# A change to a kernel

A Trainium2 kernel in Tile for eight cores. Each change is traced through the code before it is run; then its result is given, and at the end why.

## The inputs

From the reference program:

~~~python
kernel_name = 'mk_hybrid_d1_jaxref_r4_f223ac'
~~~

The reference program's inputs, by name, type and shape, before any split over the cores:

~~~text
L0_attn_a_hidden_states: bfloat16 [4, 512, 512]
L0_attn_a_Wq: bfloat16 [512, 512]
L0_attn_a_bq: bfloat16 [512]
L0_attn_a_Wk: bfloat16 [512, 512]
L0_attn_a_bk: bfloat16 [512]
L0_attn_a_Wv: bfloat16 [512, 512]
L0_attn_a_bv: bfloat16 [512]
L0_attn_a_Wo: bfloat16 [512, 512]
L0_attn_a_bo: bfloat16 [512]
L0_attn_a_truth_gate: bfloat16 [1]
L0_attn_a_balance_gate: bfloat16 [1]
L0_attn_a_order_gate: bfloat16 [1]
L0_attn_a_justice_gate: bfloat16 [1]
L0_attn_a_harmony_gate: bfloat16 [1]
L0_attn_b_in_proj_w: bfloat16 [1024, 512]
L0_attn_b_gate_proj_w: bfloat16 [1024, 512]
L0_attn_b_out_proj_w: bfloat16 [512, 1024]
L0_attn_b_conv_w: bfloat16 [1024, 4]
L0_attn_b_conv_b: bfloat16 [1024]
L0_attn_b_dt_w: bfloat16 [16, 64]
L0_attn_b_dt_b: bfloat16 [16]
L0_attn_b_A_log: bfloat16 [16, 64]
L0_attn_b_Bp: bfloat16 [16, 64]
L0_attn_b_Cp: bfloat16 [16, 64]
L0_attn_b_Dp: bfloat16 [16, 64]
L0_ffn_gate_w: bfloat16 [512, 1536]
L0_ffn_up_w: bfloat16 [512, 1536]
L0_ffn_down_w: bfloat16 [1536, 512]
L0_ffn_gate_scale: bfloat16 [1536]
L0_ffn_up_scale: bfloat16 [1536]
L0_ffn_down_scale: bfloat16 [512]
~~~

## The kernel

This version passes the check below.

~~~python
import numpy as np
import concourse.bass as bass
from concourse import mybir
from concourse.masks import make_identity
BF = mybir.dt.bfloat16
F32 = mybir.dt.float32
U16 = mybir.dt.uint16
AF = mybir.ActivationFunctionType
ALU = mybir.AluOpType
AX = mybir.AxisListType
PAIR = ("core_a", "core_b")
ALL8 = ("core_a", "core_b", "hbm")
A_ = "L0_attn_a_"
B_ = "L0_attn_b_"
F_ = "L0_ffn_"
def input_shard_spec():
    return {
        A_ + "hidden_states": (PAIR, None, None),
        A_ + "Wq": (PAIR, "hbm"),
        A_ + "Wk": (PAIR, "hbm"),
        A_ + "Wv": (PAIR, "hbm"),
        A_ + "Wo": (PAIR, "hbm"),
        B_ + "in_proj_w": (ALL8, None),
        B_ + "gate_proj_w": (ALL8, None),
        B_ + "out_proj_w": (None, ALL8),
        F_ + "gate_w": (PAIR, "hbm"),
        F_ + "up_w": (PAIR, "hbm"),
        F_ + "down_w": (PAIR, "hbm"),
        F_ + "down_scale": ("hbm",),
    }
def kernel(tc, ins, outs):
    nc = tc.nc
    v, s, gp, pe, sy = nc.vector, nc.scalar, nc.gpsimd, nc.tensor, nc.sync
    out = outs[0][:, :, :].flatten_outer_dims()
    x = ins[A_ + "hidden_states"]
    prev = np.zeros((8, 8), np.float32)
    for r in range(1, 8, 2):
        prev[r, r - 1] = 1.0
    prev_t = nc.inline_tensor(prev, name="prev_onehot")
    pid_sy = sy.partition_id()
    pid_pe = pe.partition_id()
    h_sy = sy.snap(pid_sy % 2)
    w_off = pe.snap((pid_pe % 2) * 1024)
    v_off = pe.snap((pid_pe % 2) * 2)
    a_off = pe.snap((pid_pe // 2) * 1024 + (pid_pe % 2) * 256)
    with tc.sbuf_pool(name="sb", bufs=1) as sb, tc.sbuf_pool(name="wk", bufs=3) as wk, tc.psum_pool(
        name="ps", bufs=2
    ) as ps:
        ap_cm = tc.sbuf_pool(name="ap", bufs=1)
        ap = ap_cm.__enter__()
        TAGS = {"s": 3, "st": 2, "g": 3}
        def bank(shape, dt=F32, tag="g"):
            return ps.tile(shape, dt, name="bk_" + tag, tag=tag, bufs=TAGS[tag])
        qkv = ("k", "q", "v")
        wraw = {}
        for n in qkv:
            wraw[n] = ap.tile([128, 256], BF, name="wraw_" + n)
        xt = [ap.tile([128, 512], BF, name=f"x{t}") for t in range(2)]
        x23 = ap.tile([128, 2, 512], BF, name="x23")
        xt = [xt[0][:], xt[1][:], x23[:, 0, :], x23[:, 1, :]]
        gates = ap.tile([128, 2], BF, name="gates")
        wraw["wo"] = ap.tile([128, 256], BF, name="wraw_wo")
        fraw = ap.tile([128, 3, 768], BF, name="fraw")
        s.dma_start(out=wraw["k"][:], in_=ins[A_ + "Wk"][:, :])
        s.dma_start(out=wraw["q"][:], in_=ins[A_ + "Wq"][:, :])
        for t in range(2):
            sy.dma_start(out=xt[t], in_=x[0, 128 * t : 128 * t + 128, :])
        sy.dma_start(out=x23[:], in_=x[0, 256:512, :].rearrange("(t p) d -> p t d", p=128))
        prm = ap.tile([4, 128], BF, name="prm")
        prmv = ap.tile([4, 128], BF, name="prmv")
        v1 = lambda n: ins[n][:].rearrange("(t p) -> t p", p=128)
        v2 = lambda n: ins[n][:, :].flatten().rearrange("(t p) -> t p", p=128)
        sy.dma_start(out=gates[:, 0:1], in_=ins[A_ + "order_gate"][:].partition_broadcast(128))
        sy.dma_start(out=gates[:, 1:2], in_=ins[A_ + "justice_gate"][:].partition_broadcast(128))
        sy.dma_start(out=prm[2:4, :], in_=v1(A_ + "bk")[bass.ds(h_sy * 2, 2), :])
        sy.dma_start(out=prm[0:2, :], in_=v1(A_ + "bq")[bass.ds(h_sy * 2, 2), :])
        sy.dma_start(out=wraw["v"][:], in_=ins[A_ + "Wv"][:, :])
        sy.dma_start(out=wraw["wo"][:], in_=ins[A_ + "Wo"][:, :])
        sy.dma_start(out=fraw[:, 1, :], in_=ins[F_ + "up_w"][:, :])
        sy.dma_start(out=fraw[:, 0, :], in_=ins[F_ + "gate_w"][:, :])
        sy.dma_start(
            out=fraw[:, 2, :].rearrange("p (t c) -> p t c", t=3),
            in_=ins[F_ + "down_w"][:, :].rearrange("(t p) c -> p t c", p=128),
        )
        sy.dma_start(out=prmv[:], in_=v1(A_ + "bv"))
        dsb = ap.tile([128, 256], BF, name="dsb")
        sy.dma_start(out=dsb[:], in_=ins[F_ + "down_scale"][:].partition_broadcast(128))
        mraw = ap.tile([128, 3, 512], BF, name="mraw")
        sy.dma_start(out=mraw[:, 0, :], in_=ins[B_ + "in_proj_w"][:, :])
        sy.dma_start(out=mraw[:, 1, :], in_=ins[B_ + "gate_proj_w"][:, :])
        sy.dma_start(
            out=mraw[:, 2, :].rearrange("p (t c) -> p t c", t=4),
            in_=ins[B_ + "out_proj_w"][:, :].rearrange("(t p) c -> p t c", p=128),
        )
        cwr = ap.tile([8, 128, 4], BF, name="cwr")
        sy.dma_start(out=cwr[:], in_=ins[B_ + "conv_w"][:, :].rearrange("(t p) k -> t p k", p=128))
        prm2 = ap.tile([72, 128], BF, name="prm2")
        sy.dma_start(out=prm2[0:8, :], in_=v1(B_ + "conv_b"))
        for i, n in enumerate(("A_log", "Bp", "Cp", "Dp", "dt_w")):
            sy.dma_start(out=prm2[8 + 8 * i : 16 + 8 * i, :], in_=v2(B_ + n))
        sy.dma_start(out=prm2[48:60, :], in_=v1(F_ + "gate_scale"))
        sy.dma_start(out=prm2[60:72, :], in_=v1(F_ + "up_scale"))
        xo = ap.tile([128, 2, 512], BF, name="xo")
        sy.dma_start(
            out=xo[:], in_=x[0, bass.ds(h_sy * 256, 256), :].rearrange("(t p) d -> p t d", p=128)
        )
        bob = ap.tile([128, 512], BF, name="bob")
        sy.dma_start(out=bob[:], in_=ins[A_ + "bo"][:].partition_broadcast(128))
        dtb0 = ap.tile([16, 1], BF, name="dtb0")
        sy.dma_start(out=dtb0[:], in_=ins[B_ + "dt_b"][:].unsqueeze(1))
        oneh = sb.tile([128, 8], F32, name="oneh")
        sy.dma_start(out=oneh[:], in_=prev_t[bass.ds(pid_sy, 1), :].to_broadcast([128, 8]))
        cc_tiles = {}
        sizes = dict(k=256, q=256, v=256, wo=256, gu=1536, dn=768, mam=1536, halo=12)
        for nm, f in sizes.items():
            cc_tiles[nm] = (ap if f == 256 else sb).tile([128, 8, f], BF, name="r_" + nm)
        cc_tiles["st"] = sb.tile([128, 8, 8], F32, name="r_st")
        cc_tiles["f0"] = sb.tile([128, 8, 512], BF, name="r_f0")
        cc_tiles["f1"] = sb.tile([128, 8, 512], BF, name="r_f1")
        cc_tiles["a0"] = cc_tiles["f0"]
        cc_tiles["a1"] = cc_tiles["f1"]
        for h in range(2):
            cc_tiles[f"g{h}"] = cc_tiles["f1"][:].rearrange("p (a r) f -> p a (r f)", a=2)[:, h, :].rearrange(
                "p (r f) -> p r f", r=8
            )
        order = list(cc_tiles)
        with tc.collective(
            replica_groups=[list(range(8))], shared_outs=[cc_tiles[n][:] for n in order if n not in ("a0", "a1", "g0", "g1")], sems=len(order)
        ) as cc, tc.manual_schedule(
            engines={
                mybir.EngineType.PE,
                mybir.EngineType.Activation,
                mybir.EngineType.DVE,
                mybir.EngineType.Pool,
            }
        ):
            sem = dict(zip(order, cc.sems))
            def share(nm, src):
                inc = cc.remote_dma_broadcast_einops(
                    cc_tiles[nm][:], src, remote_sem=sem[nm], repeat="R p f -> S p R f"
                )
                cc.wait_inc(sem[nm], inc, acquire=[cc_tiles[nm][:]])
                return cc_tiles[nm][:]
            idn = sb.tile([128, 128], BF, name="idn")
            make_identity(nc, idn[:])
            mhalf = sb.tile([128, 2], F32, name="mhalf")
            gp.memset(mhalf[:], -0.5)
            x1 = sb.tile([128, 2, 512], F32, name="x1")
            pos = x1[:, 0, :]
            gp.iota(pos, pattern=[[1, 512]], base=0, channel_multiplier=0, allow_small_or_imprecise_dtypes=True)
            warm = sb.tile([128, 1], F32, name="warm")
            v.memset(warm[:], 0.0)
            s.activation(warm[:], warm[:], AF.Exp)
            wz = sb.tile([128, 512], BF, name="wz")
            v.memset(wz[:], 0.0)
            def warm_pe(n, tag="g"):
                p = bank([128, 512], tag=tag)
                for _ in range(n):
                    pe.matmul(p[:], lhsT=wz[:, 0:128], rhs=wz[:, 0:512], start=True, stop=True)
            pz = bank([128, 512])
            pe.matmul(pz[:, 0:128], lhsT=wz[:, bass.ds(v_off, 128)], rhs=wz[:, 0:128], start=True, stop=True)
            warm_pe(5)
            mx = ap.tile([128, 8, 128], BF, name="mx")
            v.memset(mx[:], 0.0)
            VA = ap.tile([128, 4, 8, 33], BF, name="VA")
            post = ap.tile([128, 4], F32, name="post")
            gp.iota(post[:], pattern=[[128, 4]], base=0, channel_multiplier=1, allow_small_or_imprecise_dtypes=True)
            eob = ap.tile([128, 4], F32, name="eob")
            mk = ap.tile([128, 2], F32, name="mk")
            me = ap.tile([128, 2], F32, name="me")
            mk4 = ap.tile([128, 4], F32, name="mk4")
            for j in range(2):
                v.tensor_reduce(
                    mk[:, j : j + 1], idn[:].rearrange("p (a b c) -> p a b c", a=2, b=2)[:, :, j, :], op=ALU.add, axis=AX.XY
                )
                v.reduce_sum(mk4[:, 2 * j : 2 * j + 2], idn[:, 64 * j : 64 * j + 64].rearrange("p (i c) -> p i c", i=2), axis=AX.X)
                v.reduce_sum(me[:, j : j + 1], idn[:, 32 * (1 - j) : 128 : 64], axis=AX.X)
            def ln_stats(tiles):
                n = len(tiles)
                st = wk.tile([128, n, 6], F32, name="ln_st")
                ag = wk.tile([128, n, 2], F32, name="ln_ag")
                rs = wk.tile([128, n], F32, name="ln_rs")
                for i, t in enumerate(tiles):
                    v.bn_stats(st[:, i, :], t)
                    v.bn_aggr(ag[:, i, :], st[:, i, :])
                v.tensor_scalar(rs[:], ag[:, :, 1], 1e-5, None, op0=ALU.add)
                gp.tensor_tensor(rs[:], rs[:], mhalf[:, 0:n], op=ALU.pow)
                return ag, rs
            def ln_apply(dst, src, sc, i=0):
                ag, rs = sc
                v.tensor_scalar(dst, src, ag[:, i, 0:1], rs[:, i : i + 1], op0=ALU.subtract, op1=ALU.mult)
            def transpose4(dst, src, evac, tag="g"):
                p = bank([128, 4, 128], BF, tag=tag)
                for k in range(4):
                    pe.transpose(p[:, k, :], src(k), idn[:])
                evac(dst, p[:])
            W = {}
            wts = {}
            def att_w(n):
                wt = ap.tile([128, 2, 128], BF, name="wt_" + n)
                p = bank([128, 2, 128], BF, tag="st")
                for j in range(2):
                    pe.transpose(p[:, j, :], wraw[n][:, 128 * j : 128 * j + 128], idn[:])
                s.copy(wt[:], p[:])
                wts[n] = wt
            def att_send(n):
                W[n] = share(n, wts[n][:].rearrange("p b c -> p (b c)"))
            ff_t = ap.tile([128, 3, 768], BF, name="ff_t")
            mgs = {}
            def quant_a(i, e=v):
                e16 = wk.tile([128, 768], U16, name="e16", bufs=1)
                mgs[i] = mg = wk.tile([128, 768], BF, name="mg", bufs=3)
                v.tensor_single_scalar(e16[:], fraw[:, i, :].bitcast(U16), 0x7F80, op=ALU.bitwise_and)
                e.tensor_scalar(mg[:], e16[:].bitcast(BF), 2.0**-6, 1.5 * 2.0**20, op0=ALU.max, op1=ALU.mult)
            def quant_b(i, e):
                sm = wk.tile([128, 768], F32, name="smag", bufs=2)
                e.tensor_tensor(sm[:], fraw[:, i, :], mgs[i][:], op=ALU.add)
                e.tensor_tensor(ff_t[:, i, :], sm[:], mgs[i][:], op=ALU.subtract)
            xT = ap.tile([128, 4, 512], BF, name="xT")
            xn = [wk.tile([128, 512], BF, name="xn", bufs=4) for _ in range(4)]
            def xt_tile(t):
                transpose4(
                    xT[:, :, 128 * t : 128 * t + 128],
                    lambda k: xn[t][:, 128 * k : 128 * k + 128],
                    v.tensor_copy if t % 2 else s.copy,
                )
            cst = sb.tile([128, 2], F32, name="cst")
            isq = 1.0 / np.sqrt(32.0)
            sig = sb.tile([128, 2], F32, name="sig")
            pq = ap.tile([128, 8], F32, name="pq")
            ob = ap.tile([128, 512], BF, name="ob")
            bqs = ap.tile([128, 2], F32, name="bqs")
            kb = ap.tile([128, 2, 2], F32, name="kb")
            qb = ap.tile([128, 4, 2], F32, name="qb")
            qsc = ap.tile([128, 4], F32, name="qsc")
            bq, bk, bv = pq[:, 0:2], pq[:, 2:4], pq[:, 4:8]
            def consts():
                v.tensor_scalar(
                    cst[:, 1:2], sig[:, 1:2], float(-0.05 * isq), float(0.95 * isq), op0=ALU.mult, op1=ALU.add
                )
                v.tensor_scalar(bqs[:], bq, cst[:, 1:2], None, op0=ALU.mult)
                v.tensor_scalar(qsc[:], mk4[:], cst[:, 1:2], None, op0=ALU.mult)
                v.tensor_tensor(
                    qb[:],
                    bqs[:].unsqueeze(1).to_broadcast([128, 4, 2]),
                    mk4[:].unsqueeze(2).to_broadcast([128, 4, 2]),
                    op=ALU.mult,
                )
            def consts2():
                v.tensor_scalar(
                    cst[:, 0:1], sig[:, 0:1], 0.5 * 0.05 / 512, 0.5 * 0.05 / 512, op0=ALU.mult, op1=ALU.add
                )
                v.tensor_scalar(ob[:], pos, cst[:, 0:1], None, op0=ALU.mult)
            QA = [[ap.tile([128, 512], BF, name=f"QA{g}{j}") for j in range(4)] for g in range(2)]
            KA = [[ap.tile([128, 512], BF, name=f"KA{g}{j}") for j in range(2)] for g in range(2)]
            att = [ap.tile([128, 2, 256], BF, name=f"att{q}") for q in range(2)]
            QTS = (0, 2, 1, 3)
            def evac2(es, dst, g, cs, p, sc, bi):
                for j in range(len(es)):
                    o, b, c = dst[g][j][:, cs], bi[:, j, g : g + 1], sc[:, j : j + 1]
                    if es[j] is s:
                        s.activation(o, p, AF.Identity, bias=b, scale=c)
                    else:
                        v.tensor_scalar(o, p, c, b, op0=ALU.mult, op1=ALU.add)
            def k_evac(es, g, cs, p):
                evac2(es, KA, g, cs, p, mk, kb)
            def q_evac(es, g, cs, p):
                evac2(es, QA, g, cs, p, qsc, qb)
            def proj(n, g, cs, tag, evac, e):
                p = bank([128, cs.stop - cs.start], tag=tag)
                for k in range(4):
                    o = 512 * g + 128 * k
                    lhs = W[n].rearrange("p r f -> p (r f)")[:, o : o + 1152][:, bass.ds(w_off, 128)]
                    pe.matmul(p[:], lhsT=lhs, rhs=xT[:, k, cs], start=k == 0, stop=k == 3)
                evac(e, g, cs, p[:])
            C0, C1, CA = slice(0, 256), slice(256, 512), slice(0, 512)
            att_w("k")
            att_send("k")
            warm_pe(2)
            att_w("q")
            l01 = ln_stats([xt[i] for i in range(2)])
            att_send("q")
            warm_pe(4)
            l23 = ln_stats([xt[i] for i in range(2, 4)])
            for t in range(2):
                ln_apply(xn[t][:], xt[t], l01, t)
            for t in range(2):
                xt_tile(t)
            p = bank([128, 8], BF)
            pe.transpose(p[:, 0:4], prm[0:4, :], idn[0:4, 0:4])
            s.activation(sig[:], gates[:], AF.Tanh, scale=0.5)
            s.copy(pq[:, 0:4], p[:, 0:4])
            for t in range(2, 4):
                ln_apply(xn[t][:], xt[t], l23, t - 2)
            for j in range(2):
                v.scalar_tensor_tensor(
                    kb[:, j, :], bk, mk[:, j : j + 1], me[:, j : j + 1].to_broadcast([128, 2]), op0=ALU.mult, op1=ALU.subtract
                )
            proj("k", 0, C0, "st", k_evac, (s, v))
            att_w("v")
            att_send("v")
            for t in range(2, 4):
                xt_tile(t)
            consts()
            proj("q", 0, C0, "s", q_evac, (s, v, s, v))
            proj("k", 0, C1, "st", k_evac, (s, v))
            consts2()
            att_w("wo")
            att_send("wo")
            s.activation(eob[:], post[:], AF.Exp, scale=cst[:, 0:1])
            def proj_v(t):
                p = bank([128, 256])
                for k in range(4):
                    pe.matmul(
                        p[:].rearrange("p (m c) -> p m c", m=2),
                        lhsT=xT[:, k, 128 * t : 128 * t + 128],
                        rhs=W["v"].rearrange("p (m h) f -> p m (h f)", h=2)[
                            :, bass.ds(v_off, 2), 128 * k : 128 * k + 128
                        ],
                        start=k == 0,
                        stop=k == 3,
                    )
                s.mul(VA[:, t, :, 0:32], p[:].rearrange("p (h d) -> p h d", d=32), eob[:, t : t + 1])
            MC = (32, 0, 96, 64)
            ptn, pos_, pts = {}, {}, {}
            def head(n):
                u, i = divmod(n, 4)
                q = QTS[u // 2]
                return u, i, slice(128 * q, 128 * q + 128), u % 2, i % 2
            def S(n):
                u, i, qs, g, j = head(n)
                ban = bank([128, 512], tag="s")
                pe.matmul(ban[:], lhsT=QA[g][i][:, qs], rhs=KA[g][j][:], start=True, stop=True)
                junk = wk.tile([128, 512], BF, name="junk", bufs=3)
                v.tensor_tensor_reduce(
                    junk[:], ban[:], ob[:], 1.0, -3.0e38, ALU.add, ALU.max, accum_out=mx[:, u, MC[i] : MC[i] + 1]
                )
            def N(u):
                ptn[u] = bank([128, 128], BF)
                pe.transpose(ptn[u][:], mx[:, u, :], idn[:])
            def M(n):
                u, i, qs, g, j = head(n)
                m = slice(MC[i], MC[i] + 1)
                s.copy(QA[g][i][m, qs], ptn[u][m, :])
            def T(n):
                u, i, qs, g, j = head(n)
                ban = bank([128, 4, 128], tag="st")
                for k in range(4):
                    pe.matmul(
                        ban[:, k, :], lhsT=KA[g][j][:, 128 * k : 128 * k + 128], rhs=QA[g][i][:, qs],
                        start=True, stop=True,
                    )
                pts[n] = wk.tile([128, 4, 128], BF, name="pt", bufs=5)
                s.activation(pts[n][:], ban[:], AF.Exp)
            def P(n):
                u, i, qs, g, j = head(n)
                if i == 0:
                    pos_[u] = bank([128, 4, 33])
                po = pos_[u]
                for k in range(4):
                    pe.matmul(
                        po[:, i, :], lhsT=pts[n][:, k, :], rhs=VA[:, k, 4 * g + i, :], start=k == 0, stop=k == 3
                    )
                if i == 3:
                    rc = wk.tile([128, 4], F32, name="rc")
                    v.reciprocal(rc[:], po[:, :, 32])
                    v.tensor_tensor(
                        att[u // 4][:, (u // 2) % 2, 128 * g : 128 * g + 128].rearrange("p (h d) -> p h d", d=32),
                        po[:, :, 0:32],
                        rc[:].unsqueeze(2).to_broadcast([128, 4, 32]),
                        op=ALU.mult,
                    )
            mm_t = ap.tile([128, 3, 512], BF, name="mm_t")
            def mam_w(i):
                p = bank([128, 4, 128], BF)
                for k in range(4):
                    pe.transpose(p[:, k, :], mraw[:, i, 128 * k : 128 * k + 128], idn[:])
                if i < 2:
                    s.copy(mm_t[:, i, :], p[:].rearrange("p k c -> p (k c)"))
                else:
                    s.mul(mm_t[:, i, :], p[:].rearrange("p k c -> p (k c)"), 0.5)
            def quant_gu():
                for i in (1, 0):
                    quant_a(i)
                for i in (1, 0):
                    quant_b(i, gp)
            def quant_dn():
                quant_a(2, gp)
                quant_b(2, gp)
                gp.tensor_tensor(
                    ff_t[:, 2, :].rearrange("p (t c) -> p t c", t=3),
                    ff_t[:, 2, :].rearrange("p (t c) -> p t c", t=3),
                    dsb[:].unsqueeze(1).to_broadcast([128, 3, 256]),
                    op=ALU.mult,
                )
            WO = W["wo"].rearrange("p (m h) (b c) -> p m h b c", h=2, b=2)
            pp = sb.tile([128, 112], F32, name="pp")
            def params():
                p = bank([128, 112], BF)
                pe.transpose(p[:, 0:72], prm2[:], idn[0:72, 0:72])
                for k in range(4):
                    pe.transpose(p[:, 72 + 8 * k : 80 + 8 * k], cwr[:, :, k], idn[0:8, 0:8])
                pe.transpose(p[:, 104:108], prmv[:], idn[0:4, 0:4])
                s.copy(pp[:, 0:108], p[:, 0:108])
            cb, bpT, cpT, dpT, dtwT = pp[:, 0:8], pp[:, 16:24], pp[:, 24:32], pp[:, 32:40], pp[:, 40:48]
            gsT, usT, bv = pp[:, 48:60], pp[:, 60:72], pp[:, 104:108]
            cw = pp[:, 72:104].rearrange("p (k t) -> p k t", k=4)
            xb = ap.tile([128, 2, 512], F32, name="xb")
            acf = sb.tile([128, 8], F32, name="acf")
            bc = sb.tile([128, 8], F32, name="bc")
            dtb = sb.tile([16, 1], F32, name="dtb")
            dtw = sb.tile([128, 128], BF, name="dtw")
            hsel = sb.tile([16, 16, 64], BF, name="hsel")
            hself = hsel[:].rearrange("p h c -> p (h c)")
            dg = sb.tile([128, 8, 4, 128], BF, name="dg")
            def params2():
                s.activation(acf[:], pp[:, 8:16], AF.Exp)
                gp.tensor_scalar(acf[:], acf[:], -1.0, None, op0=ALU.mult)
                gp.tensor_tensor(bc[:], bpT, cpT, op=ALU.mult)
                gp.tensor_copy(dtb[:], dtb0[:])
                gp.memset(dtw[:], 0.0)
                gp.tensor_copy(dtw[0:64, 0:127:18], dtwT[0:64, :])
                gp.tensor_copy(dtw[64:128, 1:128:18], dtwT[64:128, :])
                gp.tensor_copy(hsel[:], idn[0:16, 0:16].unsqueeze(2).to_broadcast([16, 16, 64]))
            def diag(t):
                gp.tensor_tensor(
                    dg[:, t],
                    idn[:].unsqueeze(1).to_broadcast([128, 4, 128]),
                    cw[:, :, t : t + 1].to_broadcast([128, 4, 128]),
                    op=ALU.mult,
                )
            fT = sb.tile([128, 4, 256], BF, name="fT")
            hT = sb.tile([128, 12, 256], BF, name="hT")
            lns = {}
            def ln_a(key, src):
                lns[key] = ln_stats([src])
            def ln_b(key, src, dst, evac, tag="g"):
                xn_ = wk.tile([128, 512], BF, name="xn", bufs=4)
                ln_apply(xn_[:], src, lns[key])
                transpose4(dst, lambda k: xn_[:, 128 * k : 128 * k + 128], evac, tag=tag)
            def GU(q, i, tag):
                cs = slice(128 * q, 128 * q + 128)
                h, c = i // 6, 128 * (i % 6)
                p = bank([128, 2, 128], tag=tag)
                for w in range(2):
                    for k in range(4):
                        pe.matmul(
                            p[:, w, :], lhsT=FWg[:, 2 * k + h, w, c : c + 128], rhs=fT[:, k, cs],
                            start=k == 0, stop=k == 3,
                        )
                gl = wk.tile([128, 128], BF, name="gl", bufs=4)
                s.activation(gl[:], p[:, 0, :], AF.Silu, scale=gsT[:, i : i + 1])
                v.scalar_tensor_tensor(
                    hT[:, i, cs], p[:, 1, :], usT[:, i : i + 1], gl[:], op0=ALU.mult, op1=ALU.mult
                )
            def D(q, tag):
                p = bank([128, 512], tag=tag)
                for i in range(12):
                    pe.matmul(
                        p[:].rearrange("p (h c) -> p h c", h=2),
                        lhsT=hT[:, i, 128 * q : 128 * q + 128],
                        rhs=DW[:, i // 3, :, i % 3, :],
                        start=i == 0,
                        stop=i == 11,
                    )
                return p
            aT = ap.tile([128, 4, 256], BF, name="aT")
            def oproj_t(q):
                cs = slice(128 * q, 128 * q + 128)
                p = bank([128, 4, 128], BF)
                for k in range(4):
                    o = 512 * (k // 2) + 128 * (k % 2)
                    src = AR[q].rearrange("p r f -> p (r f)")[:, o : o + 3456][:, bass.ds(a_off, 128)]
                    pe.transpose(p[:, k, :], src, idn[:])
                for k in range(4):
                    if k < 2:
                        s.activation(aT[:, k, cs], p[:, k, :], AF.Identity, bias=bv[:, k : k + 1])
                    else:
                        v.tensor_scalar(aT[:, k, cs], p[:, k, :], bv[:, k : k + 1], None, op0=ALU.add)
            def oproj_m(q):
                cs = slice(128 * q, 128 * q + 128)
                p = bank([128, 512])
                for k in range(4):
                    pe.matmul(
                        p[:].rearrange("p (m c) -> p m c", m=4),
                        lhsT=aT[:, k, cs],
                        rhs=WO[:, :, k // 2, k % 2, :],
                        start=k == 0,
                        stop=k == 3,
                    )
                v.tensor_tensor(x1[:, q, :], p[:], xb[:, q, :], op=ALU.add)
                ln_a(("f", q), x1[:, q, :])
            def silu_load():
                s.activation(warm[:], warm[:], AF.Silu)
            LAG = 7
            AR = [None, None]
            for n in range(32 + LAG + 2):
                if n < 32:
                    S(n)
                if n == 0:
                    quant_gu()
                    FWg = share("gu", ff_t[:, 0:2, :].rearrange("p a b -> p (a b)")).rearrange(
                        "p r (a b) -> p r a b", a=2
                    )
                    proj("k", 1, CA, "st", k_evac, (s, s))
                if n == 1:
                    proj("q", 1, CA, "st", q_evac, (s, s, s, s))
                    gp.tensor_copy(VA[:, :, :, 32], eob[:].unsqueeze(2).to_broadcast([128, 4, 8]))
                    quant_dn()
                    DW = share("dn", ff_t[:, 2, :]).rearrange("p (g h) (t c) -> p g h t c", h=2, t=3)
                    gp.tensor_tensor(xb[:], xo[:], bob[:].unsqueeze(1).to_broadcast([128, 2, 512]), op=ALU.add)
                if n == 2:
                    proj("q", 0, C1, "st", q_evac, (s, s, s, s))
                if 3 <= n < 7:
                    proj_v(n - 3)
                if n % 4 == 2 and 6 <= n < 38:
                    N(n // 4 - 1)
                if n == 9:
                    params()
                    params2()
                if 0 <= n - LAG - 2 < 32:
                    P(n - LAG - 2)
                if n - LAG - 2 == 15:
                    AR[0] = share("a0", att[0][:].rearrange("p a b -> p (a b)"))
                    for t in range(8):
                        diag(t)
                if 0 <= n - LAG + 1 < 32:
                    M(n - LAG + 1)
                if 0 <= n - LAG < 32:
                    T(n - LAG)
                if n == 32:
                    oproj_t(0)
                if n == 34:
                    oproj_m(0)
            silu_load()
            AR[1] = share("a1", att[1][:].rearrange("p a b -> p (a b)"))
            for i in range(3):
                mam_w(i)
            MW = share("mam", mm_t[:].rearrange("p a b -> p (a b)")).rearrange("p r (a k c) -> p r a k c", a=3, k=4)
            warm_pe(3)
            ln_b(("f", 0), x1[:, 0, :], fT[:, :, 0:128], s.copy)
            warm_pe(3)
            for i in range(6):
                GU(0, i, "s")
            oproj_t(1)
            for i in range(6, 8):
                GU(0, i, "s")
            oproj_m(1)
            for i in range(8, 12):
                GU(0, i, "s")
            x2 = sb.tile([128, 2, 512], F32, name="x2")
            pd0 = D(0, "g")
            ln_b(("f", 1), x1[:, 1, :], fT[:, :, 128:256], s.copy)
            v.tensor_tensor(x2[:, 0, :], pd0[:], x1[:, 0, :], op=ALU.add)
            ln_a(("m", 0), x2[:, 0, :])
            for i in range(6):
                GU(1, i, "s")
            ap_cm.__exit__(None, None, None)
            mp_cm = tc.sbuf_pool(name="mp", bufs=1, reuse_waits="tile")
            mp = mp_cm.__enter__()
            mT = mp.tile([128, 4, 259], BF, name="mT")
            pr = mp.tile([128, 8, 260], BF, name="pr")
            X = mp.tile([128, 8, 256], BF, name="X")
            tg = mp.tile([128, 8, 256], BF, name="tg")
            def inproj(q, t):
                p = bank([128, 128], tag="s")
                o = 3 + 128 * q
                for k in range(4):
                    pe.matmul(p[:], lhsT=MW[:, t, 0, k, :], rhs=mT[:, k, o : o + 128], start=k == 0, stop=k == 3)
                (s.copy if q == 0 else v.tensor_copy)(pr[:, t, o : o + 128], p[:])
            def gate(q, t):
                p = bank([128, 128], tag="s")
                o = 3 + 128 * q
                for k in range(4):
                    pe.matmul(p[:], lhsT=MW[:, t, 1, k, :], rhs=mT[:, k, o : o + 128], start=k == 0, stop=k == 3)
                s.activation(tg[:, t, 128 * q : 128 * q + 128], p[:], AF.Tanh, scale=0.5)
            ln_b(("m", 0), x2[:, 0, :], mT[:, :, 3:131], s.copy)
            for i in range(6, 12):
                GU(1, i, "s")
            pd1 = D(1, "g")
            v.tensor_tensor(x2[:, 1, :], pd1[:], x1[:, 1, :], op=ALU.add)
            ln_a(("m", 1), x2[:, 1, :])
            for t in range(8):
                inproj(0, t)
                if t >= 2:
                    gate(0, t - 2)
            ln_b(("m", 1), x2[:, 1, :], mT[:, :, 131:259], s.copy)
            hl = mp.tile([128, 4, 3], BF, name="hl")
            gp.tensor_copy(hl[:], mT[:, :, 256:259])
            HL = share("halo", hl[:].rearrange("p k c -> p (k c)"))
            for t in (6, 7):
                gate(0, t)
            for t in range(8):
                inproj(1, t)
            hm = mp.tile([128, 8, 12], F32, name="hm")
            v.tensor_tensor(hm[:], HL, oneh[:].unsqueeze(2).to_broadcast([128, 8, 12]), op=ALU.mult)
            hr = mp.tile([128, 12], F32, name="hr")
            v.reduce_sum(hr[:], hm[:].rearrange("p r f -> p f r"), axis=AX.X)
            mH = mp.tile([128, 4, 3], BF, name="mH")
            v.tensor_copy(mH[:], hr[:].rearrange("p (k c) -> p k c", k=4))
            for t in range(8):
                gate(1, t)
            ph = bank([128, 8, 3])
            for t in range(8):
                for k in range(4):
                    pe.matmul(ph[:, t, :], lhsT=MW[:, t, 0, k, :], rhs=mH[:, k, :], start=k == 0, stop=k == 3)
            v.tensor_copy(pr[:, :, 0:3], ph[:])
            v.tensor_scalar(
                tg[:].rearrange("p a b -> p (a b)"), tg[:].rearrange("p a b -> p (a b)"), 1.0, None, op0=ALU.add
            )
            pd = bank([16, 256])
            XD = mp.tile([128, 8, 256], BF, name="XD")
            for t in range(8):
                p = bank([128, 256], tag="s")
                for k in range(4):
                    pe.matmul(p[:], lhsT=dg[:, t, k, :], rhs=pr[:, t, k : k + 256], start=k == 0, stop=k == 3)
                s.activation(X[:, t, :], p[:], AF.Silu, bias=cb[:, t : t + 1])
                v.scalar_tensor_tensor(
                    XD[:, t, :], X[:, t, :], dpT[:, t : t + 1], tg[:, t, :], op0=ALU.mult, op1=ALU.mult
                )
                if t in (3, 5):
                    for j in (t - 3, t - 2):
                        pe.matmul(
                            pd[:], lhsT=dtw[:, 16 * j : 16 * j + 16], rhs=X[:, j, :], start=j == 0, stop=False
                        )
            for t in range(4, 8):
                pe.matmul(pd[:], lhsT=dtw[:, 16 * t : 16 * t + 16], rhs=X[:, t, :], start=False, stop=t == 7)
            zr = mp.tile([16, 256], BF, name="zr")
            gp.memset(zr[:], 0.0)
            sp = mp.tile([16, 2, 256], BF, name="sp")
            s.activation(sp[:, 0, :], pd[:], AF.Softplus, bias=dtb[:])
            v.tensor_tensor_scan(sp[:, 1, :], sp[:, 0, :], zr[:], 0.0, op0=ALU.add, op1=ALU.add)
            dec = mp.tile([128, 8, 256], F32, name="dec")
            pcm = mp.tile([128, 8, 256], BF, name="pcm")
            GP = mp.tile([128, 8, 256], BF, name="GP")
            cT = mp.tile([128, 8, 256], BF, name="cT")
            s1 = mp.tile([128, 8, 256], BF, name="s1")
            fs = mp.tile([128, 8], F32, name="fs")
            po_ = [bank([128, 512]) for _ in range(2)]
            wout = lambda t: MW[:, t, 2, :, :].rearrange("p k c -> p (k c)")
            def out_mm(src, t, start=False):
                for q in range(2):
                    pe.matmul(
                        po_[q][:], lhsT=src[:, t, 128 * q : 128 * q + 128], rhs=wout(t), start=start, stop=False
                    )
            for t in range(4):
                out_mm(XD, t, t == 0)
            def mix(t):
                v.tensor_tensor(cT[:, t, :], s1[:, t, :], tg[:, t, :], op=ALU.mult)
            for t in range(8):
                p = bank([128, 2, 256], tag="s")
                for c in range(2):
                    pe.matmul(
                        p[:, c, :], lhsT=hself[:, 128 * t : 128 * t + 128], rhs=sp[:, c, :], start=True, stop=True
                    )
                if t < 4:
                    out_mm(XD, 4 + t)
                s.activation(dec[:, t, :], p[:, 0, :], AF.Exp, scale=acf[:, t : t + 1])
                s.activation(pcm[:, t, :], p[:, 1, :], AF.Exp, scale=acf[:, t : t + 1])
                drv = mp.tile([128, 256], F32, name="drv", bufs=3)
                v.scalar_tensor_tensor(drv[:], p[:, 0, :], bc[:, t : t + 1], X[:, t, :], op0=ALU.mult, op1=ALU.mult)
                if t >= 1:
                    mix(t - 1)
                v.tensor_tensor_scan(s1[:, t, :], dec[:, t, :], drv[:], 0.0, op0=ALU.mult, op1=ALU.add)
                gp.tensor_tensor(GP[:, t, :], pcm[:, t, :], tg[:, t, :], op=ALU.mult)
                if t >= 3:
                    out_mm(cT, t - 3)
            v.tensor_copy(fs[:], s1[:, :, 255])
            FS = share("st", fs[:])
            mix(7)
            for t in range(5, 8):
                out_mm(cT, t)
            sm8 = mp.tile([128, 8, 8], F32, name="sm8")
            v.tensor_tensor(sm8[:], FS, oneh[:].unsqueeze(2).to_broadcast([128, 8, 8]), op=ALU.mult)
            si = mp.tile([128, 8], F32, name="si")
            v.reduce_sum(si[:], sm8[:].rearrange("p r f -> p f r"), axis=AX.X)
            for t in range(8):
                if t % 3 == 1:
                    s.mul(GP[:, t, :], GP[:, t, :], si[:, t : t + 1])
                else:
                    v.tensor_scalar(GP[:, t, :], GP[:, t, :], si[:, t : t + 1], None, op0=ALU.mult)
            silu_load()
            x3 = mp.tile([128, 2, 512], F32, name="x3")
            def fix(q):
                for t in range(8):
                    pe.matmul(
                        po_[q][:], lhsT=GP[:, t, 128 * q : 128 * q + 128], rhs=wout(t), start=False, stop=t == 7
                    )
                v.tensor_tensor(x3[:, q, :], po_[q][:], x2[:, q, :], op=ALU.add)
            fix(0)
            ln_a(("h", 0), x3[:, 0, :])
            fix(1)
            warm_pe(4)
            ln_b(("h", 0), x3[:, 0, :], fT[:, :, 0:128], s.copy)
            ln_a(("h", 1), x3[:, 1, :])
            fin = [mp.tile([128, 512], BF, name=f"fin{q}") for q in range(2)]
            ov = out.rearrange("(r q p) d -> q p r d", r=8, q=2)
            for q in range(2):
                for i in range(12):
                    if q == 0 and i == 3:
                        ln_b(("h", 1), x3[:, 1, :], fT[:, :, 128:256], s.copy)
                    GU(q, i, "s")
                if q == 0:
                    p = D(q, "g")
                    v.tensor_tensor(fin[q][:], p[:], x3[:, q, :], op=ALU.add)
                    R = share("f0", fin[q][:])
                    for c in range(2):
                        sy.dma_start(out=ov[q, :, 4 * c : 4 * c + 4, :], in_=R[:, 4 * c : 4 * c + 4, :])
                    continue
                for h in range(2):
                    p = bank([128, 256], tag="g")
                    hs = slice(256 * h, 256 * h + 256)
                    for i in range(12):
                        pe.matmul(
                            p[:], lhsT=hT[:, i, 128 * q : 128 * q + 128], rhs=DW[:, i // 3, h, i % 3, :],
                            start=i == 0, stop=i == 11,
                        )
                    fh = mp.tile([128, 256], BF, name=f"fin1{h}")
                    v.tensor_tensor(fh[:], p[:], x3[:, q, hs], op=ALU.add)
                    R = share(f"g{h}", fh[:])
                    (sy if h == 0 else s).dma_start(out=ov[q, :, :, hs], in_=R)
            mp_cm.__exit__(None, None, None)
~~~

## The check

Each version is built for the chip and then run in the instruction-level simulator with its race detector on. The run must end, and the outputs must be finite and agree with the reference within bounds. A version can fail by a data race, a semaphore race, a deadlock, NaN or inf, wrong values, a read of memory that it has not written, or a refusal by the build. The simulator fills memory that was never written with NaN and refuses most reads of bytes that still belong to an earlier tile. Tile gives a tile its slot at its first write; tiles of one tag take their slots in the order in which the code first writes them, while other ready work may be reordered; a deadlock over slots is found when the kernel is built. The race detector takes semaphore waits and drains, with what follows from them, as order. Queue order serves between TensorE's matmuls and transposes, except in the row-tile case below; on another engine it does not order a compute instruction's write after an earlier compute instruction's read, whatever the distance. It also counts as data races, when nothing orders them, two engines on one PSUM bank and 32-partition quadrant, reads included; two matmuls from different row tiles of one tiling mode into one bank and quadrant; and two Pool instructions in which different Q7 cores both read or both write the same 16 partitions, the cores being counted from each operand's start partition. A wait on an engine's compute instruction covers its earlier compute instructions. Most reads of SBUF or PSUM bytes last written under another tensor's name are refused, padding included.

## Change 1, to the kernel above

~~~diff
--- before.py
+++ after.py
@@ -159,7 +159,7 @@
                     pe.matmul(p[:], lhsT=wz[:, 0:128], rhs=wz[:, 0:512], start=True, stop=True)
             pz = bank([128, 512])
             pe.matmul(pz[:, 0:128], lhsT=wz[:, bass.ds(v_off, 128)], rhs=wz[:, 0:128], start=True, stop=True)
-            warm_pe(5)
+            warm_pe(3)
             mx = ap.tile([128, 8, 128], BF, name="mx")
             v.memset(mx[:], 0.0)
             VA = ap.tile([128, 4, 8, 33], BF, name="VA")
@@ -231,28 +231,19 @@
             ob = ap.tile([128, 512], BF, name="ob")
             bqs = ap.tile([128, 2], F32, name="bqs")
             kb = ap.tile([128, 2, 2], F32, name="kb")
-            qb = ap.tile([128, 4, 2], F32, name="qb")
-            qsc = ap.tile([128, 4], F32, name="qsc")
             bq, bk, bv = pq[:, 0:2], pq[:, 2:4], pq[:, 4:8]
             def consts():
                 v.tensor_scalar(
                     cst[:, 1:2], sig[:, 1:2], float(-0.05 * isq), float(0.95 * isq), op0=ALU.mult, op1=ALU.add
                 )
                 v.tensor_scalar(bqs[:], bq, cst[:, 1:2], None, op0=ALU.mult)
-                v.tensor_scalar(qsc[:], mk4[:], cst[:, 1:2], None, op0=ALU.mult)
-                v.tensor_tensor(
-                    qb[:],
-                    bqs[:].unsqueeze(1).to_broadcast([128, 4, 2]),
-                    mk4[:].unsqueeze(2).to_broadcast([128, 4, 2]),
-                    op=ALU.mult,
-                )
-            def consts2():
-                v.tensor_scalar(
+                gp.tensor_scalar(
                     cst[:, 0:1], sig[:, 0:1], 0.5 * 0.05 / 512, 0.5 * 0.05 / 512, op0=ALU.mult, op1=ALU.add
                 )
-                v.tensor_scalar(ob[:], pos, cst[:, 0:1], None, op0=ALU.mult)
+                gp.tensor_scalar(ob[:], pos, cst[:, 0:1], None, op0=ALU.mult)
             QA = [[ap.tile([128, 512], BF, name=f"QA{g}{j}") for j in range(4)] for g in range(2)]
             KA = [[ap.tile([128, 512], BF, name=f"KA{g}{j}") for j in range(2)] for g in range(2)]
+            QP = [ap.tile([128, 512], BF, name=f"QP{g}") for g in range(2)]
             att = [ap.tile([128, 2, 256], BF, name=f"att{q}") for q in range(2)]
             QTS = (0, 2, 1, 3)
             def evac2(es, dst, g, cs, p, sc, bi):
@@ -265,7 +256,9 @@
             def k_evac(es, g, cs, p):
                 evac2(es, KA, g, cs, p, mk, kb)
             def q_evac(es, g, cs, p):
-                evac2(es, QA, g, cs, p, qsc, qb)
+                s.activation(QP[g][:, cs], p, AF.Identity, bias=bqs[:, g : g + 1], scale=cst[:, 1:2])
+            def q_mask(g, i, cs):
+                v.tensor_scalar(QA[g][i][:, cs], QP[g][:, cs], mk4[:, i : i + 1], None, op0=ALU.mult)
             def proj(n, g, cs, tag, evac, e):
                 p = bank([128, cs.stop - cs.start], tag=tag)
                 for k in range(4):
@@ -282,29 +275,31 @@
             att_send("q")
             warm_pe(4)
             l23 = ln_stats([xt[i] for i in range(2, 4)])
-            for t in range(2):
-                ln_apply(xn[t][:], xt[t], l01, t)
+            for t in range(4):
+                ln_apply(xn[t][:], xt[t], (l01, l23)[t // 2], t % 2)
             for t in range(2):
                 xt_tile(t)
             p = bank([128, 8], BF)
             pe.transpose(p[:, 0:4], prm[0:4, :], idn[0:4, 0:4])
             s.activation(sig[:], gates[:], AF.Tanh, scale=0.5)
             s.copy(pq[:, 0:4], p[:, 0:4])
-            for t in range(2, 4):
-                ln_apply(xn[t][:], xt[t], l23, t - 2)
-            for j in range(2):
-                v.scalar_tensor_tensor(
-                    kb[:, j, :], bk, mk[:, j : j + 1], me[:, j : j + 1].to_broadcast([128, 2]), op0=ALU.mult, op1=ALU.subtract
-                )
-            proj("k", 0, C0, "st", k_evac, (s, v))
-            att_w("v")
-            att_send("v")
+            gp.tensor_tensor(
+                kb[:],
+                mk[:].unsqueeze(2).to_broadcast([128, 2, 2]),
+                bk.unsqueeze(1).to_broadcast([128, 2, 2]),
+                op=ALU.mult,
+            )
+            gp.tensor_tensor(kb[:], kb[:], me[:].unsqueeze(2).to_broadcast([128, 2, 2]), op=ALU.subtract)
             for t in range(2, 4):
                 xt_tile(t)
             consts()
-            proj("q", 0, C0, "s", q_evac, (s, v, s, v))
+            proj("k", 0, C0, "st", k_evac, (s, v))
             proj("k", 0, C1, "st", k_evac, (s, v))
-            consts2()
+            proj("q", 0, C0, "s", q_evac, None)
+            for i in range(4):
+                q_mask(0, i, C0)
+            att_w("v")
+            att_send("v")
             att_w("wo")
             att_send("wo")
             s.activation(eob[:], post[:], AF.Exp, scale=cst[:, 0:1])
@@ -341,7 +336,7 @@
             def M(n):
                 u, i, qs, g, j = head(n)
                 m = slice(MC[i], MC[i] + 1)
-                s.copy(QA[g][i][m, qs], ptn[u][m, :])
+                (v.tensor_copy if n >= 22 else s.copy)(QA[g][i][m, qs], ptn[u][m, :])
             def T(n):
                 u, i, qs, g, j = head(n)
                 ban = bank([128, 4, 128], tag="st")
@@ -375,10 +370,7 @@
                 p = bank([128, 4, 128], BF)
                 for k in range(4):
                     pe.transpose(p[:, k, :], mraw[:, i, 128 * k : 128 * k + 128], idn[:])
-                if i < 2:
-                    s.copy(mm_t[:, i, :], p[:].rearrange("p k c -> p (k c)"))
-                else:
-                    s.mul(mm_t[:, i, :], p[:].rearrange("p k c -> p (k c)"), 0.5)
+                v.tensor_scalar(mm_t[:, i, :], p[:].rearrange("p k c -> p (k c)"), 0.5 if i == 2 else 1.0, None, op0=ALU.mult)
             def quant_gu():
                 for i in (1, 0):
                     quant_a(i)
@@ -434,10 +426,21 @@
             lns = {}
             def ln_a(key, src):
                 lns[key] = ln_stats([src])
-            def ln_b(key, src, dst, evac, tag="g"):
-                xn_ = wk.tile([128, 512], BF, name="xn", bufs=4)
-                ln_apply(xn_[:], src, lns[key])
-                transpose4(dst, lambda k: xn_[:, 128 * k : 128 * k + 128], evac, tag=tag)
+            def ln_x(key, src):
+                lns[key] = (lns[key], wk.tile([128, 512], BF, name="xn", bufs=4))
+                (ag, rs), xn_ = lns[key]
+                for h in range(2):
+                    hs = slice(256 * h, 256 * h + 256)
+                    v.tensor_scalar(
+                        xn_[:, hs], src[:, hs], ag[:, 0, 0:1], rs[:, 0:1], op0=ALU.subtract, op1=ALU.mult
+                    )
+            def ln_t(key, dst, es=None):
+                xn_ = lns[key][1]
+                p = bank([128, 4, 128], BF)
+                for k in range(4):
+                    pe.transpose(p[:, k, :], xn_[:, 128 * k : 128 * k + 128], idn[:])
+                for h in range(2):
+                    (es or (s.copy, v.tensor_copy))[h](dst[:, 2 * h : 2 * h + 2, :], p[:, 2 * h : 2 * h + 2, :])
             def GU(q, i, tag):
                 cs = slice(128 * q, 128 * q + 128)
                 h, c = i // 6, 128 * (i % 6)
@@ -453,9 +456,11 @@
                 v.scalar_tensor_tensor(
                     hT[:, i, cs], p[:, 1, :], usT[:, i : i + 1], gl[:], op0=ALU.mult, op1=ALU.mult
                 )
-            def D(q, tag):
-                p = bank([128, 512], tag=tag)
+            def D(q, mid=None):
+                p = bank([128, 512])
                 for i in range(12):
+                    if i == 7 and mid:
+                        mid()
                     pe.matmul(
                         p[:].rearrange("p (h c) -> p h c", h=2),
                         lhsT=hT[:, i, 128 * q : 128 * q + 128],
@@ -504,13 +509,17 @@
                     )
                     proj("k", 1, CA, "st", k_evac, (s, s))
                 if n == 1:
-                    proj("q", 1, CA, "st", q_evac, (s, s, s, s))
+                    proj("q", 1, CA, "st", q_evac, None)
+                    for i in range(4):
+                        q_mask(1, i, CA)
                     gp.tensor_copy(VA[:, :, :, 32], eob[:].unsqueeze(2).to_broadcast([128, 4, 8]))
                     quant_dn()
                     DW = share("dn", ff_t[:, 2, :]).rearrange("p (g h) (t c) -> p g h t c", h=2, t=3)
                     gp.tensor_tensor(xb[:], xo[:], bob[:].unsqueeze(1).to_broadcast([128, 2, 512]), op=ALU.add)
                 if n == 2:
-                    proj("q", 0, C1, "st", q_evac, (s, s, s, s))
+                    proj("q", 0, C1, "st", q_evac, None)
+                    for i in range(4):
+                        q_mask(0, i, C1)
                 if 3 <= n < 7:
                     proj_v(n - 3)
                 if n % 4 == 2 and 6 <= n < 38:
@@ -518,12 +527,13 @@
                 if n == 9:
                     params()
                     params2()
+                if n == 38:
+                    ln_x(("f", 0), x1[:, 0, :])
+                    ln_t(("f", 0), fT[:, :, 0:128], (v.tensor_copy, v.tensor_copy))
                 if 0 <= n - LAG - 2 < 32:
                     P(n - LAG - 2)
                 if n - LAG - 2 == 15:
                     AR[0] = share("a0", att[0][:].rearrange("p a b -> p (a b)"))
-                    for t in range(8):
-                        diag(t)
                 if 0 <= n - LAG + 1 < 32:
                     M(n - LAG + 1)
                 if 0 <= n - LAG < 32:
@@ -534,26 +544,28 @@
                     oproj_m(0)
             silu_load()
             AR[1] = share("a1", att[1][:].rearrange("p a b -> p (a b)"))
-            for i in range(3):
-                mam_w(i)
-            MW = share("mam", mm_t[:].rearrange("p a b -> p (a b)")).rearrange("p r (a k c) -> p r a k c", a=3, k=4)
-            warm_pe(3)
-            ln_b(("f", 0), x1[:, 0, :], fT[:, :, 0:128], s.copy)
-            warm_pe(3)
-            for i in range(6):
+            for t in range(3):
+                diag(t)
+            for i in range(12):
                 GU(0, i, "s")
-            oproj_t(1)
-            for i in range(6, 8):
-                GU(0, i, "s")
-            oproj_m(1)
-            for i in range(8, 12):
-                GU(0, i, "s")
+                if i in (0, 1, 2):
+                    mam_w(i)
+                if i == 2:
+                    MW = share("mam", mm_t[:].rearrange("p a b -> p (a b)")).rearrange(
+                        "p r (a k c) -> p r a k c", a=3, k=4
+                    )
+                if i == 5:
+                    oproj_t(1)
+                if i == 7:
+                    oproj_m(1)
+            for t in range(3, 8):
+                diag(t)
             x2 = sb.tile([128, 2, 512], F32, name="x2")
-            pd0 = D(0, "g")
-            ln_b(("f", 1), x1[:, 1, :], fT[:, :, 128:256], s.copy)
+            ln_x(("f", 1), x1[:, 1, :])
+            pd0 = D(0, lambda: ln_t(("f", 1), fT[:, :, 128:256]))
             v.tensor_tensor(x2[:, 0, :], pd0[:], x1[:, 0, :], op=ALU.add)
             ln_a(("m", 0), x2[:, 0, :])
-            for i in range(6):
+            for i in range(3):
                 GU(1, i, "s")
             ap_cm.__exit__(None, None, None)
             mp_cm = tc.sbuf_pool(name="mp", bufs=1, reuse_waits="tile")
@@ -574,17 +586,18 @@
                 for k in range(4):
                     pe.matmul(p[:], lhsT=MW[:, t, 1, k, :], rhs=mT[:, k, o : o + 128], start=k == 0, stop=k == 3)
                 s.activation(tg[:, t, 128 * q : 128 * q + 128], p[:], AF.Tanh, scale=0.5)
-            ln_b(("m", 0), x2[:, 0, :], mT[:, :, 3:131], s.copy)
-            for i in range(6, 12):
+            ln_x(("m", 0), x2[:, 0, :])
+            for i in range(3, 12):
                 GU(1, i, "s")
-            pd1 = D(1, "g")
+            pd1 = D(1, lambda: ln_t(("m", 0), mT[:, :, 3:131]))
             v.tensor_tensor(x2[:, 1, :], pd1[:], x1[:, 1, :], op=ALU.add)
             ln_a(("m", 1), x2[:, 1, :])
+            ln_x(("m", 1), x2[:, 1, :])
             for t in range(8):
                 inproj(0, t)
                 if t >= 2:
                     gate(0, t - 2)
-            ln_b(("m", 1), x2[:, 1, :], mT[:, :, 131:259], s.copy)
+            ln_t(("m", 1), mT[:, :, 131:259])
             hl = mp.tile([128, 4, 3], BF, name="hl")
             gp.tensor_copy(hl[:], mT[:, :, 256:259])
             HL = share("halo", hl[:].rearrange("p k c -> p (k c)"))
@@ -598,13 +611,15 @@
             v.reduce_sum(hr[:], hm[:].rearrange("p r f -> p f r"), axis=AX.X)
             mH = mp.tile([128, 4, 3], BF, name="mH")
             v.tensor_copy(mH[:], hr[:].rearrange("p (k c) -> p k c", k=4))
-            for t in range(8):
+            for t in range(6):
                 gate(1, t)
             ph = bank([128, 8, 3])
             for t in range(8):
                 for k in range(4):
                     pe.matmul(ph[:, t, :], lhsT=MW[:, t, 0, k, :], rhs=mH[:, k, :], start=k == 0, stop=k == 3)
             v.tensor_copy(pr[:, :, 0:3], ph[:])
+            for t in (6, 7):
+                gate(1, t)
             v.tensor_scalar(
                 tg[:].rearrange("p a b -> p (a b)"), tg[:].rearrange("p a b -> p (a b)"), 1.0, None, op0=ALU.add
             )
@@ -646,7 +661,7 @@
             for t in range(4):
                 out_mm(XD, t, t == 0)
             def mix(t):
-                v.tensor_tensor(cT[:, t, :], s1[:, t, :], tg[:, t, :], op=ALU.mult)
+                (gp if t in (1, 3, 5) else v).tensor_tensor(cT[:, t, :], s1[:, t, :], tg[:, t, :], op=ALU.mult)
             for t in range(8):
                 p = bank([128, 2, 256], tag="s")
                 for c in range(2):
@@ -689,19 +704,19 @@
                 v.tensor_tensor(x3[:, q, :], po_[q][:], x2[:, q, :], op=ALU.add)
             fix(0)
             ln_a(("h", 0), x3[:, 0, :])
+            ln_x(("h", 0), x3[:, 0, :])
             fix(1)
-            warm_pe(4)
-            ln_b(("h", 0), x3[:, 0, :], fT[:, :, 0:128], s.copy)
             ln_a(("h", 1), x3[:, 1, :])
+            ln_t(("h", 0), fT[:, :, 0:128])
             fin = [mp.tile([128, 512], BF, name=f"fin{q}") for q in range(2)]
             ov = out.rearrange("(r q p) d -> q p r d", r=8, q=2)
             for q in range(2):
                 for i in range(12):
+                    GU(q, i, "s")
                     if q == 0 and i == 3:
-                        ln_b(("h", 1), x3[:, 1, :], fT[:, :, 128:256], s.copy)
-                    GU(q, i, "s")
+                        ln_x(("h", 1), x3[:, 1, :])
                 if q == 0:
-                    p = D(q, "g")
+                    p = D(q, lambda: ln_t(("h", 1), fT[:, :, 128:256]))
                     v.tensor_tensor(fin[q][:], p[:], x3[:, q, :], op=ALU.add)
                     R = share("f0", fin[q][:])
                     for c in range(2):
~~~

### Trace

Step 1. The hunks in order.
- `warm_pe(5)` becomes `warm_pe(3)`: fewer matmuls into one "g" bank that nobody reads.
- `qb` and `qsc` go. `consts2` folds into `consts`, with `cst[:, 0:1]` and `ob` now written by Pool. `QP` is new in pool ap (2 x [128,512] BF).
- `q_evac` writes `QP`; `q_mask` writes `QA`.
- Prologue: all four `ln_apply` come first, `kb` moves to Pool, the projections are reordered, and the "v" send is later.
- `M` uses the vector engine for n >= 22.
- `mam_w` evacuates on the vector engine.
- `ln_b` splits into `ln_x` (tag "xn") and `ln_t` (tag "g"). `D` gains `mid`, run at i == 7.
- Loop: the masks at n = 1 and 2, `ln_x`/`ln_t` for f0 at n == 38, `diag` moved out.
- Tail: `mam_w`, the "mam" share, `oproj_t(1)` and `oproj_m(1)` sit inside the GU loop. Ap is closed after three GU(1).
- Mamba part: m0, m1 and two gates move; `mix` 1, 3, 5 go to Pool.
- Head: `ln_x`/`ln_t` for h0, h1; `warm_pe(4)` goes.

Step 2. Does pool space still fit? In bytes per partition, padded to 32:
- sb: `oneh` 32, receive tiles 78272, `idn` 256, `mhalf` 32, `x1` 4096, `warm` 32, `wz` 1024, `cst`+`sig` 64, `pp` 448, `acf`/`bc`/`dtb` 96, `dtw` 256, `hsel` 2048, `dg` 8192, `fT` 2048, `hT` 6144, `x2` 4096. Sum 107136.
- wk: LN 384, `e16` 1536, `mg` 4608, `smag` 6144, `xn` 4096, `junk` 3072, `pt` 5120, `rc` 96, `gl` 1024. Sum 26080.
- ap: inputs through `dtb0` 19264, `r_k/q/v/wo` 16384, `mx` 2048, `VA` 2112, five small tiles 160, `wt` 2048, `ff_t` 4608, `xT` 4096, `pq` 32, `ob` 1024, `bqs`+`kb` 64, `QA` 8192, `KA` 4096, `QP` 2048, `att` 2048, `mm_t` 3072, `xb` 4096, `aT` 2048. Sum 77440.

The total is 210656. The Trainium skill's SBUF page gives about 208 KiB usable on trn2, which is 212992. About 2.3 KB remain, so it fits unless the builder holds back more than that.

Step 3. Is the query arithmetic the same? Before: `p*(mk4*cst1) + bqs*mk4`. Now `QP = p*cst1 + bqs`, rounded to BF, then multiplied by `mk4[:, i]`, which is 0 or 1 as a sum over identity blocks. The rounding to BF is the same. `bias=bqs[:, g : g + 1]` matches the old `bi[:, j, g]`.

Coverage: QA[0] columns 0-255 are written in the prologue, QA[1] in full at n=1, QA[0] columns 256-511 at n=2. S(0..3) uses q=0, g=0; S(4) uses g=1; S(8) is the first with q=2, g=0. Every mask precedes its reader. The first M is M(0) at n=6, so no mask overwrites a row that M placed.

Step 4. `kb`: `mk` unsqueezed at 2 varies over j and `bk` unsqueezed at 1 varies over g, so `kb[j,g] = mk[j]*bk[g]`, then minus `me[j]`. That equals the old formula. Operands are SBUF F32, legal for Pool. `pq` is written by `s.copy(pq[:, 0:4]...)` just above. The in-place second op has equal start partitions, so each core reads its own lanes.

Step 5. `ob` on Pool: `pos` is x1 row 0, from `gp.iota`, not overwritten until `oproj_m(0)` at n=34. The scalar `cst[:, 0:1]` is written by the preceding Pool op, from `sig`, written earlier by the tanh. `eob` and S read afterwards. None of these touch PSUM.

Step 6. Prologue order. `consts` follows the `pq` and `sig` writes, and the k projections follow `kb` and all four `xt_tile`. "st" tiles come as `att_w("k")`, `att_w("q")`, k C0, k C1, v, wo, each drained at once, so two slots suffice. W["v"] is first read at n=3, W["wo"] at n=34. Both sends precede.

Step 7. `M` on two engines: for u=5, M(20) and M(21) are ScalarE, M(22) and M(23) VectorE, all reading `ptn[5]`. Could that be a bank conflict? The rows are 32, 0, 96 and 64, four different quadrants, and Tile serializes same-bank pairs of two engines within a tensor besides. The write is [1,128] BF in SBUF, reached through dim 0.

Step 8. "g" slots (3), where a late reader would mean deadlock.
- At n=34: `ptn[7]`, `pos_[6]`, oproj p. That is three.
- At n=38: M(31) ran at n=37, so `ptn[7]` is done. `pos_[7]` opened at n=37 (28 = 4*7). With the `ln_t` bank, two.
- GU loop: `mam_w`, `oproj_t`, `oproj_m` take one each, drained on the spot.
- `D(0, mid)`: `pd0` plus the transpose bank, two. The same holds for D(1) and the head's D(0).
- Head `ln_t(h0)`: it comes after fix(1), when both `po_` have been read by the x3 adds.

No ring needs an instruction written later.

Step 9. Does `mid` break the accumulation? The transposes at i == 7 clear bits in their own bank only. The PSUM page says that a transpose clears the bits of its own bank, and `pd0` is another bank. Matmuls 7 to 11 keep adding.

Step 10. `ln_t` evacuates halves with ScalarE and VectorE out of one bank. The halves share quadrants, so simultaneous reads would collide, but both read the same tile `p`, and Tile's same-bank tracking orders them. The two halves cover k 0-1 and 2-3, so `dst` is complete.

Step 11. `lns` states: each key sees `ln_a`, then `ln_x`, then `ln_t`.
- f0: n=34, then 38.
- f1: `oproj_m(1)`, before D(0), mid.
- m0: after pd0, after mp opens, mid of D(1).
- m1, h0 and h1 likewise; h1's `ln_x` is at i == 3 and its `ln_t` in D(0).

`(ag, rs), xn_` unpacks properly. At most two "xn" tiles are live of four. No call to `ln_b` or to the old `D(q, tag)` remains.

Step 12. First reads after moves: GU(0) reads `fT[..0:128]`, filled at n=38. GU(1) reads the upper half, filled in D(0). `inproj(0)` reads `mT` 3:131, filled in D(1), and MW, set at i == 2. `dg` is filled before the convolution. Head GU(1) reads the half rewritten in D(0)'s `mid`, whose old readers ended earlier. Old ap tiles are not named after the exit: `aT`, `xb`, WO and `mraw` all end inside GU(0). Tile must still wait for the `mm_t` send before reuse, and that send precedes the exit in program order.

Step 13. Late moves. `gate(1, 6)` and `gate(1, 7)` stay before the in-place `tg` + 1.0. `mix` on Pool reads s1[t], scanned in the previous trip, and tg; `out_mm(cT, t-3)` at trip 4 reads cT[1], written at trip 2. cT[5] is written at trip 6 and read after the loop. All SBUF from partition 0, so Pool's cores keep their own partitions. `mam_w` with 1.0 or 0.5 gives the old values.

Step 14. The reuse of r_f1 by g0 and g1 after a1: `oproj_t(1)` still feeds x1, x2, m1 and the halo, which every core waits for before the final sends. The order carries through data.

Step 15. Weighing: no fault was found. The riskiest new access is the split evacuation in `ln_t`, two engines on one bank, closed by both halves being reads of the one tile `p`, which Tile orders. The space margin of 2.3 KB is the remaining doubt. The forecast is a pass.

Verdict before the run: it passes the check (chance of passing: 87 in 100).

### Result

The version passed the check.

## Why change 1 passed

A near version read memory that it had not written, or went out of bounds:

~~~text
concourse.bass_interp.WorkerFailure: Worker process crashed during simulation: 1 (exit code 1), 2 (exit code 1), 3 (exit code 1), 4 (exit code 1), 5 (exit code 1), 6 (exit code 1), 7 (exit code 1), 8 (exit code 1)
Worker 1 raised RuntimeError: Attempt to read data for sbuf tensor mm_t_357 (id: 86) accessed memory that's uninitialized
(The other workers' errors are in this exception's `raised`, and on stderr.)
~~~

From that version to this one:

~~~diff
--- before.py
+++ after.py
@@ -547,9 +547,12 @@
             for t in range(3):
                 diag(t)
-            MW = share("mam", mm_t[:].rearrange("p a b -> p (a b)")).rearrange("p r (a k c) -> p r a k c", a=3, k=4)
             for i in range(12):
                 GU(0, i, "s")
                 if i in (0, 1, 2):
                     mam_w(i)
+                if i == 2:
+                    MW = share("mam", mm_t[:].rearrange("p a b -> p (a b)")).rearrange(
+                        "p r (a k c) -> p r a k c", a=3, k=4
+                    )
                 if i == 5:
                     oproj_t(1)
~~~

The place that broke in the near version is the moved "mam" send. `MW = share("mam", mm_t[:]...)` pushes this core's `mm_t` to all eight cores, so all three rows must be written first. Each is written by `mam_w(i)` through `v.tensor_scalar(mm_t[:, i, :], ...)`. Change 1 puts those calls in the GU loop under `if i in (0, 1, 2):` and the send behind them under `if i == 2:`. On the trip i == 2 the code writes row 2 first and sends afterwards, so the send depends on all three writes.

The near version differs only there: its `share` stands above `for i in range(12):`, before any `mam_w`. At that point `mm_t` has no writer in the code, so there is no write for the send to wait on. The message fits: "Attempt to read data for sbuf tensor mm_t_357 ... accessed memory that's uninitialized". The later calls cannot help a send already placed ahead of them.

The rule comes from the code's order, with the check's refusal of unwritten memory: Tile derives dependencies from the accesses traced so far. In the kernel before change 1, `for i in range(3): mam_w(i)` stood directly before the send. The readers of `MW` (`inproj`, `gate`, the matmuls into `ph`, `wout`) come later still.

On a chip. No chip run of this version is shown, and a pass in the simulator leaves that open.

The trace in hindsight. No step alone decided it. The nearest was step 12, with "MW, set at i == 2" and the `mm_t` send placed before the exit; it did not ask whether the three `mam_w` writes come before that send. The risk the near run exposed was thus only half closed, and step 15 ranked `ln_t` as riskiest instead.

One false statement, in step 11: "At most two "xn" tiles are live of four". That holds for the `lns` keys, but in the prologue all four tiles of that tag are live, since all four `ln_apply` precede the first `xt_tile`. Four slots still suffice.

The space sums recount to 210656, leaving about 2,200 bytes under about 212,800; the build's acceptance settles that doubt.

To carry over. When a change moves a broadcast and the helpers that fill its source into a loop, run the trips by hand and check that every slice of the source is written, in code order, before the send.
